# A change to a kernel

A Trainium2 kernel in Tile. Each change is traced through the code before it is run; then its result is given, and at the end why.

## The kernel

This version passes the check below. Parts that the changes do not touch are left out, as marked.

~~~python
from contextlib import ExitStack
import concourse.bass as bass
import concourse.tile as tile
from concourse import mybir
from concourse._compat import with_exitstack
from concourse.masks import make_identity
F32 = mybir.dt.float32
F32R = mybir.dt.float32r
AF = mybir.ActivationFunctionType
ALU = mybir.AluOpType
AX = mybir.AxisListType
P = 128
NH = 16
GH = 2
NG = NH // GH
PB = 2
# ... lines 17 to 19 left out
WARM = 24
PASSES = ((0, 0), (0, 1), (1, 0))
PRODUCTS = (
# ... lines 23 to 44 left out
):
    nc = tc.nc
    T, F = x.shape
    FC = F // P
    E = expert_b.shape[0]
    N = 512
    B = T // N
    NT = N // P
    KC = FC // 2
    VH = NH // 4
    VW = VH * P
    PSUM = bass.MemoryType.PSUM
# ... lines 57 to 64 stand in the diff
    ps_mm = pool(ctx, "ps_mm", 4, space=PSUM)
    ps_sc = pool(ctx, "ps_sc", 3, space=PSUM)
    ps_o = pool(ctx, "ps_o", 1, space=PSUM)
    def tok(b, t):
        return bass.ds(b * N + t * P, P)
    def split_hi(hi, src):
        nc.scalar.copy(hi, src)
    def split_lo(eng, lo, src, hi):
        eng.tensor_tensor(lo, src, hi.bitcast(F32), ALU.subtract)
    slopes = const.tile([P, NH], F32, tag="slopes", name="slopes")
    rb = const.tile([P, E], F32, tag="rb", name="rb")
    rw = const.tile([P, FC, E], F32, tag="rw", name="rw")
    nw = const.tile([P, NH], F32, tag="nw", name="nw")
    ident = const.tile([P, P], F32, tag="ident", name="ident")
# ... lines 79 to 92 stand in the diff
        for b in range(B) for h in range(NH)
    }
    def make_first():
        nc.gpsimd.memset(mhalf, -0.5)
        make_identity(nc, ident)
        nc.gpsimd.memset(ones, 1.0)
    def warm_up(n):
        ps = ps_o.tile([P, P], F32, tag="o", name="warm")
        for _ in range(n):
            nc.tensor.transpose(ps, ident, ident)
    def make_dist():
        nc.gpsimd.iota(
            dist[:, 0, :], pattern=[[-1, P]], base=0, channel_multiplier=1,
            allow_small_or_imprecise_dtypes=True,
        )
        nc.gpsimd.iota(
            dist[:, 1, :], pattern=[[-1, P]], base=-1, channel_multiplier=0,
# ... lines 110 to 123 stand in the diff
                d[:, 0, :], d[:, 0, :], pattern=[[1, P]],
# ... lines 125 to 145 stand in the diff
            dst, src, stats[b][:, t, 0:1], rstd[b][:, t : t + 1], ALU.subtract, ALU.mult
        )
    def rsqrt(dst, var, scale, eps, name):
        n = dst.shape[1]
        v = small.tile([P, NT], F32, tag="var", name=f"v_{name}")
        nc.vector.tensor_scalar(v[:, 0:n], var, scale, eps, ALU.mult, ALU.add)
        nc.gpsimd.tensor_tensor(dst, v[:, 0:n], mhalf[:, 0:n], ALU.pow)
    xts = {}
    def load_x(stage, b, t):
        xt = stage.tile([P, F], F32, tag="x", name=f"x_{b}_{t}")
        nc.sync.dma_start(out=xt, in_=x[tok(b, t), :])
        xts[b, t] = xt
    def layer_norm(b, t):
        xt = xts[b, t]
# ... lines 160 to 163 left out
        normalise(xt, xt, b, t)
    xfs = {}
    def transpose(stage, p, j, t):
        b = p * PB + j
        if j == 0:
            xfs[p, t] = stage.tile([P, PB, FC, P], F32, tag="xf", name=f"xf_{p}_{t}", bufs=2)
        pt = ps_sc.tile([P, FC, P], F32, tag="sc", name=f"pt_{b}_{t}")
# ... lines 171 to 198 stand in the diff
                ps, xfs[p, t][:, j, c, :], rw[:, c, :], start=(c == 0), stop=(c == FC - 1)
            )
        nc.vector.tensor_tensor(scores[b][:, t, :], ps, rb, ALU.add)
    def route(b):
        sc = scores[b]
        top = small.tile([P, NT], F32, tag="top", name=f"top_{b}")
        nc.vector.reduce_max(top, sc, axis=AX.X)
        nc.vector.tensor_tensor(sc, sc, top[:, :, None].to_broadcast([P, NT, E]), ALU.subtract)
        nc.scalar.activation(sc, sc, AF.Exp)
        den = small.tile([P, NT], F32, tag="den", name=f"den_{b}")
# ... lines 209 to 258 stand in the diff
            wa = wp.tile([P, 2, 2, w], F32R, tag="wa", name=f"wa_{n}")
            wb = wp.tile([P, 2, w], F32R, tag="wb", name=f"wb_{n}")
            ws = wp.tile([P, 2, 4, w], F32R, tag="ws", name=f"ws_{n}")
            self.of = {"A11": wa[:, :, 0], "A12": wa[:, :, 1], "A22": wb}
            self.of |= {f"S{i + 1}": ws[:, :, i] for i in range(4)}
            def part(w, src, eng):
                def do():
                    split_hi(w[:, 0], src)
                    split_lo(eng, w[:, 1], src, w[:, 0])
# ... lines 268 to 275 left out
    def unit(name, operands, c11, rest, after):
# ... lines 277 to 281 left out
        def add(dst, bank, what):
            nc.vector.tensor_tensor(dst, bank, what, ALU.add)
        for i, (wn, xn, k, first) in enumerate(PRODUCTS):
            if i < 3:
                banks[k] = ps_mm.tile([P, N], F32, tag="mm", name=f"u{k}_{name}")
            ps = banks[k]
            for c in range(KC):
                for n, (wi, xi) in enumerate(PASSES):
                    lhsT, rhs = operands(wn, xn, wi, xi, c)
                    nc.tensor.matmul(
                        ps, lhsT, rhs, start=(first and c == 0 and n == 0),
                        stop=(c == KC - 1 and n == len(PASSES) - 1),
                        skip_group_check=not first,
                    )
            if i == 0:
                nc.scalar.copy(temp("s1"), ps)
            elif i == 1:
                add(temp("a"), ps, s["s1"])
            elif i == 2:
                add(temp("e"), ps, s["a"])
# ... lines 302 to 312 stand in the diff
        sg = wk.tile([P, N], F32, tag="sg", name=f"sg_{name}")
        nc.scalar.activation(sg, src, AF.Sigmoid)
        nc.vector.tensor_tensor(dst, src, sg, ALU.mult)
    def v_weights(p, g, rawp, sump, wp):
        def loads(raw):
            r = raw.rearrange("p i k (c w) -> p i (k c) w", c=KC)
            per = VH // GH
            return [
                (r[:, i, :, bass.ts(j, GH * P)], w_v[(2 * g + i) * per + j])
# ... lines 322 to 340 stand in the diff
        def loads(raw):
            return [
                (raw[:, i].rearrange("p k w -> p (k w)"), w_head[hd, kind])
# ... lines 344 to 382 stand in the diff
    def chunks(a):
        return a.rearrange("p (c m) -> p c m", m=P)
    def scores_qk(b, h, attp):
        s, d = (b, h), dec[b // PB, h]
        q, k = chunks(qs[s]), chunks(ks[s])
        pa = ps_sc.tile([P, NT, P], F32, tag="sc", name=f"sa_{b}_{h}")
        for c in range(NT):
            nc.tensor.matmul(pa[:, c], k[:, c], q[:, c], start=True, stop=True)
        pk = ps_sc.tile([P, NT - 1, P], F32, tag="sc", name=f"kt_{b}_{h}")
        for c in range(NT - 1):
            nc.tensor.transpose(pk[:, c], k[:, c], ident)
        at[s] = attp.tile([P, NT, P], F32, tag="at", name=f"at_{b}_{h}")
        nc.vector.tensor_tensor(
            at[s], pa, d[:, 0, None, :].to_broadcast([P, NT, P]), ALU.mult
        )
        kd[s] = attp.tile([P, NT - 1, P], F32, tag="kd", name=f"kd_{b}_{h}")
        nc.scalar.activation(kd[s], pk, AF.Copy, scale=kdecay[:, h : h + 1])
        qd[s] = attp.tile([P, NT - 1, P], F32, tag="qd", name=f"qd_{b}_{h}")
        nc.gpsimd.tensor_tensor(
# ... lines 402 to 408 stand in the diff
        for c in range(NT - 1):
            nc.tensor.matmul(ps[:, c], kd[s][:, c], v_of(b, h, c), start=True, stop=True)
        r = attp.tile([P, NT - 1, P], F32, tag="st", name=f"st_{b}_{h}")
        nc.scalar.copy(r[:, 0], ps[:, 0])
        for c in range(1, NT - 1):
            nc.vector.scalar_tensor_tensor(
# ... lines 415 to 423 stand in the diff
            if c > 0:
                nc.tensor.matmul(o, st[s][:, c - 1], qd[s][:, c - 1], start=False, stop=True)
        y = attp.tile([P, N], F32, tag="y", name=f"y_{b}_{h}")
# ... lines 427 to 445 stand in the diff
            nc.tensor.matmul(
# ... lines 447 to 511 stand in the diff
                layer_norm(p * PB + j, t)
# ... lines 513 to 658 stand in the diff
    import concourse.tile as _tile
    from concourse import mybir as _mybir
    from concourse.bass_utils import run_bass_kernel_spmd as _run
    a = {k.split("_", 2)[2]: _np.asarray(v) for k, v in inputs.items()}
    x = a["hidden_states"]
    F = x.shape[-1]
    FC = F // P
    wr = a["w_qkv"].reshape(NH, 3, P, FC, P)
# ... lines 667 to 669 left out
    w_o = a["w_out"].reshape(F, NG, GH, P).transpose(1, 3, 2, 0)
# ... lines 671 to 683 left out
    args = [
        nc.dram_tensor(k, v.shape, _mybir.dt.from_np(v.dtype), kind="ExternalInput").ap()
        for k, v in arrays.items()
    ]
    T = arrays["in_x_dram"].shape[0]
    args.append(nc.dram_tensor("out_dram", (T, F), F32, kind="ExternalOutput").ap())
# ... lines 690 to 694 left out
~~~

## The check

Each version is built for the chip and then run in the instruction-level simulator with its race detector on. The run must end, and the outputs must be finite and agree with the reference within bounds. A version can fail by a data race, a semaphore race, a deadlock, NaN or inf, wrong values, a read of memory that it has not written, or a refusal by the build. The simulator fills memory that was never written with NaN and refuses most reads of bytes that still belong to an earlier tile. Tile gives a tile its slot at its first write; tiles of one tag take their slots in the order in which the code first writes them, while other ready work may be reordered; a deadlock over slots is found when the kernel is built.

## Change 1, to the kernel above

~~~diff
--- before.py
+++ after.py
@@ -57,8 +57,11 @@
     DRAM = bass.MemoryType.DRAM
     def pool(stack, name, bufs=1, **kw):
         return stack.enter_context(tc.tile_pool(name=name, bufs=bufs, **kw))
+    def left(stack, name, bufs=1):
+        return pool(stack, name, bufs, side="left", reuse_waits="tile")
+    def right(stack, name, bufs=1):
+        return pool(stack, name, bufs, side="right", reuse_waits="tile")
     const = pool(ctx, "const")
-    xb = pool(ctx, "xb")
     wk = pool(ctx, "wk", 2)
     small = pool(ctx, "small", 4)
     dram = pool(ctx, "dram", space=DRAM)
@@ -79,14 +82,18 @@
     ones = const.tile([P, 1], F32, tag="ones", name="ones")
     mhalf = const.tile([P, NT], F32, tag="mhalf", name="mhalf")
     dist = const.tile([P, 2, P], F32, tag="dist", name="dist")
-    left = const.tile([P, 1], F32, tag="left", name="left")
+    rest_of = const.tile([P, 1], F32, tag="rest_of", name="rest_of")
     kdecay = const.tile([P, NH], F32, tag="kdecay", name="kdecay")
     bdecay = const.tile([P, NH], F32, tag="bdecay", name="bdecay")
-    ebs = const.tile([P, 2, F], F32R, tag="ebs", name="ebs")
     decay_d = [dram.tile([P, 2, P], F32, tag=f"decay{h}", name=f"decay_{h}") for h in range(NH)]
     v_d = {
         (b, g): dram.tile([NT, P, VW], F32, tag=f"v{b}_{g}", name=f"v_{b}_{g}")
         for b in range(B) for g in range(NH // VH)
+    }
+    xf_d = [dram.tile([P, PB, FC, P], F32, tag=f"xf{t}", name=f"xf_{t}") for t in range(NT)]
+    wT_d = [dram.tile([P, NT, P], F32, tag=f"wT{b}", name=f"wTd_{b}") for b in range(B)]
+    blocks_d = {
+        n: dram.tile([P, 2, KC, N], F32, tag=f"b{n}", name=f"bd_{n}") for _, n, _, _ in PRODUCTS
     }
     y_d = {
         (b, h): dram.tile([P, N], F32, tag=f"y{b}_{h}", name=f"y_{b}_{h}")
@@ -110,14 +117,15 @@
             allow_small_or_imprecise_dtypes=True,
         )
         nc.gpsimd.iota(
-            left, pattern=[[0, 1]], base=1 - P, channel_multiplier=1,
+            rest_of, pattern=[[0, 1]], base=1 - P, channel_multiplier=1,
             allow_small_or_imprecise_dtypes=True,
         )
         nc.gpsimd.tensor_scalar(dist[:, 0, :], dist[:, 0, :], 0.0, None, ALU.min)
-    def make_decays(stage):
-        nc.scalar.activation(kdecay, slopes, AF.Exp, scale=left[:, 0:1])
-        nc.scalar.activation(bdecay, slopes, AF.Exp, scale=-float(P))
-        for h in range(NH):
+    def make_decays(stage, hs):
+        if hs[0] == 0:
+            nc.scalar.activation(kdecay, slopes, AF.Exp, scale=rest_of[:, 0:1])
+            nc.scalar.activation(bdecay, slopes, AF.Exp, scale=-float(P))
+        for h in hs:
             d = stage.tile([P, 2, P], F32, tag="mkdecay", name=f"mkdecay_{h}", bufs=2)
             nc.scalar.activation(d, dist, AF.Exp, scale=slopes[:, h : h + 1])
             nc.gpsimd.affine_select(
@@ -125,21 +133,21 @@
                 compare_op=ALU.is_ge, fill=0.0, base=0, channel_multiplier=-1,
             )
             nc.sync.dma_start(out=decay_d[h], in_=d)
-    def load_eb(stage):
-        raw = stage.tile([P, F], F32, tag="x", name="raw_eb")
-        nc.sync.dma_start(out=raw[0:E, :], in_=expert_b)
-        nc.sync.dma_start(out=raw[E : 2 * E, :], in_=expert_b)
-        split_hi(ebs[:, 0, :], raw)
-        split_lo(nc.gpsimd, ebs[:, 1, :], raw, ebs[:, 0, :])
     stats = [const.tile([P, NT, 2], F32, tag=f"stats{b}", name=f"stats{b}") for b in range(B)]
     rstd = [const.tile([P, NT], F32, tag=f"rstd{b}", name=f"rstd{b}") for b in range(B)]
     rms = [const.tile([P, NT], F32, tag=f"rms{b}", name=f"rms{b}") for b in range(B)]
     sumw = [const.tile([P, NT], F32, tag=f"sumw{b}", name=f"sumw{b}") for b in range(B)]
-    BN = ("B11", "B21", "B22")
-    TN = ("T1", "T2", "T3", "T4")
-    bsum = xb.tile([P, len(BN), 2, KC, N], F32R, tag="bsum", name="bsum")
-    tsum = xb.tile([P, len(TN), 2, KC, N], F32R, tag="tsum", name="tsum")
-    blocks = {n: bsum[:, i] for i, n in enumerate(BN)} | {n: tsum[:, i] for i, n in enumerate(TN)}
+    xb_stack = ExitStack()
+    XN = [n for _, n, _, _ in PRODUCTS]
+    NX = 3
+    xa = pool(ctx, "xa")
+    xb = left(xb_stack, "xb")
+    blocks = {}
+    def block(p, i, xpool, slot):
+        n = XN[i]
+        blocks[p, n] = xpool.tile([P, 2, KC, N], F32R, tag=f"x{slot}", name=f"blk_{n}_{p}")
+    def load_block(p, i):
+        nc.sync.dma_start(out=blocks[p, XN[i]].bitcast(F32), in_=blocks_d[XN[i]])
     scores, wT, sq = {}, {}, {}
     def normalise(dst, src, b, t):
         nc.vector.tensor_scalar(
@@ -171,28 +179,42 @@
         for c in range(FC):
             nc.tensor.transpose(pt[:, c, :], xts[b, t][:, bass.ts(c, P)], ident)
         nc.scalar.copy(xfs[p, t][:, j], pt)
-    def combine(stage, p, t):
-        xf = xfs[p, t]
-        b11, b12, b21, b22 = xf[:, 0, 0:KC], xf[:, 1, 0:KC], xf[:, 0, KC:], xf[:, 1, KC:]
-        s = stage.tile([P, len(TN), KC, P], F32, tag="ts", name=f"ts_{p}_{t}", bufs=1)
-        sub = lambda d, a, b: nc.vector.tensor_tensor(d, a, b, ALU.subtract)
+    def halves(xf):
+        return xf[:, 0, 0:KC], xf[:, 1, 0:KC], xf[:, 0, KC:], xf[:, 1, KC:]
+    def split_blocks(p, t, eng, srcs):
+        for n, src in srcs:
+            blk = blocks[p, n][:, :, :, bass.ts(t, P)]
+            split_hi(blk[:, 0], src)
+            split_lo(eng, blk[:, 1], src, blk[:, 0])
+    def combine(stage, p, t, eng):
+        b11, b12, b21, b22 = halves(xfs[p, t])
+        s = stage.tile([P, 4, KC, P], F32, tag="ts", name=f"ts_{p}_{t}_{len(xfs)}", bufs=1)
+        sub = lambda d, a, b: eng.tensor_tensor(d, a, b, ALU.subtract)
         sub(s[:, 0], b12, b11)
         sub(s[:, 1], b22, s[:, 0])
         sub(s[:, 2], b22, b12)
         sub(s[:, 3], b21, s[:, 1])
-        bt, tt = bsum[:, :, :, :, bass.ts(t, P)], tsum[:, :, :, :, bass.ts(t, P)]
-        first = xf[:, 0].rearrange("p (k c) m -> p k c m", c=KC)
-        for hi, lo, src in (
-            (bt[:, 0:2, 0], bt[:, 0:2, 1], first),
-            (tt[:, :, 0], tt[:, :, 1], s),
-            (bt[:, 2, 0], bt[:, 2, 1], b22),
-        ):
-            split_hi(hi, src)
-            split_lo(nc.vector, lo, src, hi)
-    def logits(p, j, t):
+        split_blocks(p, t, eng, (
+            ("B11", b11), ("T2", s[:, 1]), ("T1", s[:, 0]), ("B21", b21), ("T3", s[:, 2]),
+            ("B22", b22), ("T4", s[:, 3]),
+        ))
+    def plain(p, t, eng):
+        b11, b12, b21, b22 = halves(xfs[p, t])
+        split_blocks(p, t, eng, (("B11", b11), ("T1", b12), ("B21", b21), ("B22", b22)))
+    def save_xf(t):
+        nc.sync.dma_start(out=xf_d[t], in_=xfs[0, t])
+    def load_xf(stage, t):
+        xfs[0, t] = stage.tile([P, PB, FC, P], F32, tag="xf", name=f"xf_again_{t}", bufs=2)
+        nc.sync.dma_start(out=xfs[0, t], in_=xf_d[t])
+    def save_blocks(t):
+        for n in XN:
+            nc.sync.dma_start(
+                out=blocks_d[n][:, :, :, bass.ts(t, P)], in_=blocks[1, n][:, :, :, bass.ts(t, P)].bitcast(F32),
+            )
+    def logits(stage, p, j, t):
         b = p * PB + j
         if t == 0:
-            scores[b] = wk.tile([P, NT, E], F32, tag="scores", name=f"scores_{b}")
+            scores[b] = stage.tile([P, NT, E], F32, tag="scores", name=f"scores_{b}")
         ps = ps_sc.tile([P, E], F32, tag="sc", name=f"lg_{b}_{t}")
         for c in range(FC):
             nc.tensor.matmul(
@@ -209,50 +231,61 @@
         nc.vector.reduce_sum(den, sc, axis=AX.X)
         nc.vector.reciprocal(den, den)
         nc.vector.tensor_tensor(sc, sc, den[:, :, None].to_broadcast([P, NT, E]), ALU.mult)
-    def route_best(b):
+    def route_best(stage, b):
         sc = scores[b]
         best = small.tile([P, NT, TOP_K], F32, tag="best", name=f"best_{b}")
-        rest = wk.tile([P, NT, E], F32, tag="sg", name=f"rest_{b}")
+        rest = stage.tile([P, NT, E], F32, tag="rest", name=f"rest_{b}", bufs=1)
         for t in range(NT):
             nc.vector.max(best[:, t, :], sc[:, t, :])
             nc.vector.match_replace(rest[:, t, :], best[:, t, :], sc[:, t, :], 0.0)
         nc.vector.reduce_sum(sumw[b], best, axis=AX.X)
         nc.vector.tensor_tensor(sc, sc, rest, ALU.subtract)
-    def route_split(b):
+    def route_split(stage, b):
         sc = scores[b]
         hi = small.tile([P, NT, E], F32R, tag="whi", name=f"whi_{b}", bufs=1)
-        both = wk.tile([P, NT, 2, E], F32, tag="sg", name=f"wboth_{b}")
+        both = stage.tile([P, NT, 2, E], F32, tag="both", name=f"wboth_{b}", bufs=1)
         nc.vector.tensor_copy(hi, sc)
         nc.vector.tensor_copy(both[:, :, 0, :], hi.bitcast(F32))
         nc.vector.tensor_tensor(both[:, :, 1, :], sc, hi.bitcast(F32), ALU.subtract)
         wT[b] = both
-    def route_transpose(b):
+    def route_transpose(stage, b):
         both = wT[b]
         pw = ps_sc.tile([P, NT, P], F32, tag="sc", name=f"pw_{b}")
         for t in range(NT):
             nc.tensor.transpose(pw[:, t, :], both[:, t].rearrange("p a e -> p (a e)"), ident)
-        wT[b] = wk.tile([P, NT, P], F32R, tag="wT", name=f"wT_{b}")
-        nc.scalar.copy(wT[b], pw)
+        w = stage.tile([P, NT, P], F32R, tag="wT", name=f"wT_{b}", bufs=1)
+        nc.scalar.copy(w, pw)
+        nc.sync.dma_start(out=wT_d[b], in_=w.bitcast(F32))
     class Weights:
         def __init__(self, name, width, rawp, sump, wp, loads):
             self.name, self.width = name, width
             self.rawp, self.sump, self.wp, self.loads = rawp, sump, wp, loads
+            self.of = {}
         def load(self):
             w = self.width
             self.raw = self.rawp.tile([P, 2, 2, w], F32, tag="raw", name=f"raw_{self.name}")
             for dst, src in self.loads(self.raw):
                 nc.sync.dma_start(out=dst, in_=src)
-        def sums(self):
-            w, r = self.width, self.raw
-            s = self.sump.tile([P, 4, w], F32, tag="sum", name=f"sum_{self.name}")
-            self.sum = s
-            g = nc.gpsimd.tensor_tensor
-            return [
-                lambda: g(s[:, 0], r[:, 1, 0], r[:, 1, 1], ALU.add),
-                lambda: g(s[:, 1], s[:, 0], r[:, 0, 0], ALU.subtract),
-                lambda: g(s[:, 2], r[:, 0, 0], r[:, 1, 0], ALU.subtract),
-                lambda: g(s[:, 3], r[:, 0, 1], s[:, 1], ALU.subtract),
-            ]
+        def sum_of(self, i, eng):
+            r = self.raw
+            if i == 0:
+                self.sum = self.sump.tile([P, 4, self.width], F32, tag="sum", name=f"sum_{self.name}")
+            s = self.sum
+            a, b, op = (
+                (r[:, 1, 0], r[:, 1, 1], ALU.add),
+                (s[:, 0], r[:, 0, 0], ALU.subtract),
+                (r[:, 0, 0], r[:, 1, 0], ALU.subtract),
+                (r[:, 0, 1], s[:, 1], ALU.subtract),
+            )[i]
+            eng.tensor_tensor(s[:, i], a, b, op)
+        def place(self, n):
+            self.of[n] = self.wp.tile([P, 2, self.width], F32R, tag="w", name=f"w_{n}_{self.name}")
+        def split_one(self, n, eng):
+            src = self.sum[:, int(n[1]) - 1] if n[0] == "S" else self.raw[:, int(n[1]) - 1, int(n[2]) - 1]
+            if n not in self.of:
+                self.place(n)
+            split_hi(self.of[n][:, 0], src)
+            split_lo(eng, self.of[n][:, 1], src, self.of[n][:, 0])
         def splits(self, lo_engines):
             w, r, s, wp = self.width, self.raw, self.sum, self.wp
             n = self.name
@@ -302,11 +335,29 @@
             elif i == 3:
                 c11(ps)
             else:
-                dst, then = rest[i - 4]
+                dst, then = rest[i - 4]()
                 add(dst, ps, s["e" if i == 4 else "a"])
                 then(dst)
             for f in after[i]:
                 f()
+    def plain_unit(name, operands, sink, after):
+        for i in range(2):
+            ps = [ps_mm.tile([P, N], F32, tag="mm", name=f"d{i}{j}_{name}") for j in range(2)]
+            for k in range(2):
+                for j in range(2):
+                    xn = (("B11", "T1"), ("B21", "B22"))[k][j]
+                    for c in range(KC):
+                        for n, (wi, xi) in enumerate(PASSES):
+                            lhsT, rhs = operands(f"A{i + 1}{k + 1}", xn, wi, xi, c)
+                            nc.tensor.matmul(
+                                ps[j], lhsT, rhs, start=(k == 0 and c == 0 and n == 0),
+                                stop=(k == 1 and c == KC - 1 and n == len(PASSES) - 1),
+                            )
+                    if k == 1:
+                        sink(i, j, ps[j])
+                for fs in after[3 * i + k :][: 1 if k == 0 else 2 + i]:
+                    for f in fs:
+                        f()
     def nothing():
         return [[] for _ in PRODUCTS]
     def silu_of(dst, src, name):
@@ -322,19 +373,22 @@
                 for i in range(2) for j in range(per)
             ]
         return Weights(f"v_{p}_{g}", KC * VW, rawp, sump, wp, loads)
-    def v_unit(p, g, t, w, outp, after):
+    def v_unit(p, g, t, w, outp, after, direct=False):
         name = f"v_{p}_{g}_{t}"
         def operands(wn, xn, wi, xi, c):
-            return blocks[xn][:, xi, c, bass.ts(t, P)], w.of[wn][:, wi, bass.ts(c, VW)]
+            return blocks[p, xn][:, xi, c, bass.ts(t, P)], w.of[wn][:, wi, bass.ts(c, VW)]
         def sink(i, j):
             dst = outp.tile([P, VW], F32, tag="vout", name=f"vo{i}{j}_{name}")
             def then(src):
                 silu_of(dst, src, f"{i}{j}_{name}")
                 nc.sync.dma_start(out=v_d[p * PB + j, 2 * g + i][t], in_=dst)
             return dst, then
+        if direct:
+            plain_unit(name, operands, lambda i, j, ps: sink(i, j)[1](ps), after)
+            return
         unit(
             name, operands, lambda ps: sink(0, 0)[1](ps),
-            [sink(1, 1), sink(0, 1), sink(1, 0)], after,
+            [lambda: sink(1, 1), lambda: sink(0, 1), lambda: sink(1, 0)], after,
         )
     qs, ks, gts, vin, dec, at, kd, qd, st = ({} for _ in range(9))
     def head_weights(p, name, a, b, pools):
@@ -344,39 +398,44 @@
                 for i, (hd, kind) in enumerate((a, b))
             ]
         return Weights(f"{name}_{p}", KC * P, *pools, loads)
-    def head_operands(w):
+    def head_operands(p, w):
         def operands(wn, xn, wi, xi, c):
-            return w.of[wn][:, wi, bass.ts(c, P)], blocks[xn][:, xi, c]
+            return w.of[wn][:, wi, bass.ts(c, P)], blocks[p, xn][:, xi, c]
         return operands
     def qk_unit(p, h, w, attp, after):
         b0 = p * PB
-        for j in range(PB):
-            qs[b0 + j, h] = attp.tile([P, N], F32, tag="q", name=f"q_{b0 + j}_{h}", bufs=4)
-            ks[b0 + j, h] = attp.tile([P, N], F32, tag="k", name=f"k_{b0 + j}_{h}", bufs=4)
-        s = lambda d, k: (d, lambda src: silu_of(d, src, f"{k}_{p}_{h}"))
+        def sink(to, tag, j):
+            def make():
+                dst = attp.tile([P, N], F32, tag=tag, name=f"{tag}_{b0 + j}_{h}", bufs=3)
+                to[b0 + j, h] = dst
+                return dst, lambda src: silu_of(dst, src, f"{tag}{j}_{p}_{h}")
+            return make
         unit(
-            f"qk_{p}_{h}", head_operands(w),
-            lambda ps: silu_of(qs[b0, h], ps, f"q0_{p}_{h}"),
-            [s(ks[b0 + 1, h], "k1"), s(qs[b0 + 1, h], "q1"), s(ks[b0, h], "k0")], after,
+            f"qk_{p}_{h}", head_operands(p, w), lambda ps: sink(qs, "q", 0)()[1](ps),
+            [sink(ks, "k", 1), sink(qs, "q", 1), sink(ks, "k", 0)], after,
         )
     def gate_unit(p, g, w, attp, after):
         b0, h = p * PB, g * GH
-        for j in range(PB):
-            for i in range(GH):
-                gts[b0 + j, h + i] = attp.tile([P, N], F32, tag="gate", name=f"gt_{b0 + j}_{h + i}", bufs=6)
-        s = lambda d: (d, lambda src: nc.scalar.activation(d, src, AF.Sigmoid))
+        def sink(j, i):
+            def make():
+                if (b0, h) not in gts:
+                    for i2 in range(GH):
+                        for j2 in range(PB):
+                            s = (b0 + j2, h + i2)
+                            gts[s] = attp.tile([P, N], F32, tag="gate", name="gt_%d_%d" % s, bufs=6)
+                dst = gts[b0 + j, h + i]
+                return dst, lambda src: nc.scalar.activation(dst, src, AF.Sigmoid)
+            return make
         unit(
-            f"g_{p}_{g}", head_operands(w),
-            lambda ps: nc.scalar.activation(gts[b0, h], ps, AF.Sigmoid),
-            [s(gts[b0 + 1, h + 1]), s(gts[b0 + 1, h]), s(gts[b0, h + 1])], after,
+            f"g_{p}_{g}", head_operands(p, w), lambda ps: sink(0, 0)()[1](ps),
+            [sink(1, 1), sink(1, 0), sink(0, 1)], after,
         )
-    def load_v(p, g, attp):
-        for j in range(PB):
+    def load_v(p, h, attp):
+        for j in reversed(range(PB)):
             b = p * PB + j
-            vin[b, g] = attp.tile([P, NT, GH * P], F32, tag="vin", name=f"vin_{b}_{g}", bufs=4)
-            per = VH // GH
-            src = v_d[b, g // per].rearrange("t p w -> p t w")
-            nc.sync.dma_start(out=vin[b, g], in_=src[:, :, bass.ts(g % per, GH * P)])
+            vin[b, h] = attp.tile([P, NT, P], F32, tag="vin", name=f"vin_{b}_{h}", bufs=5)
+            src = v_d[b, h // VH].rearrange("t p w -> p t w")
+            nc.sync.dma_start(out=vin[b, h], in_=src[:, :, bass.ts(h % VH, P)])
     def load_decay(p, h, attp):
         dec[p, h] = attp.tile([P, 2, P], F32, tag="dec", name=f"dec_{p}_{h}", bufs=3)
         nc.sync.dma_start(out=dec[p, h], in_=decay_d[h])
@@ -402,7 +461,7 @@
             qd[s], q[:, 1:], d[:, 1, None, :].to_broadcast([P, NT - 1, P]), ALU.mult
         )
     def v_of(b, h, c):
-        return vin[b, h // GH][:, c, bass.ts(h % GH, P)]
+        return vin[b, h][:, c]
     def states(b, h, attp):
         s = (b, h)
         ps = ps_sc.tile([P, NT - 1, P], F32, tag="sc", name=f"ss_{b}_{h}")
@@ -415,9 +474,9 @@
                 r[:, c], r[:, c - 1], bdecay[:, h : h + 1], ps[:, c], ALU.mult, ALU.add
             )
         st[s] = r
-    def attend(b, h, attp):
+    def attend(b, h, attp, psum=(ps_o, "o")):
         s = (b, h)
-        po = ps_o.tile([P, N], F32, tag="o", name=f"o_{b}_{h}")
+        po = psum[0].tile([P, N], F32, tag=psum[1], name=f"o_{b}_{h}")
         for c in range(NT):
             o = chunks(po)[:, c]
             nc.tensor.matmul(o, v_of(b, h, c), at[s][:, c], start=True, stop=(c == 0))
@@ -427,19 +486,19 @@
         nc.vector.scalar_tensor_tensor(y, po, nw[:, h : h + 1], gts[s], ALU.mult, ALU.mult)
         nc.sync.dma_start(out=y_d[s], in_=y)
         if h == 0:
-            sq[b] = wk.tile([P, N], F32, tag="sqs", name=f"sqs_{b}")
+            sq[b] = attp.tile([P, N], F32, tag="sqs", name=f"sqs_{b}")
             nc.scalar.activation(sq[b], po, AF.Square)
         else:
-            s1 = wk.tile([P, N], F32, tag="sqt", name=f"sq_{b}_{h}", bufs=1)
+            s1 = attp.tile([P, N], F32, tag="sqt", name=f"sq_{b}_{h}", bufs=1)
             nc.scalar.activation(s1, po, AF.Square)
             nc.gpsimd.tensor_tensor(sq[b], sq[b], s1, ALU.add)
     def attention(p, h, attp):
         b0, b1 = p * PB, p * PB + 1
         f = lambda g, b: [lambda: g(b, h, attp)]
-        return [
-            [], f(scores_qk, b1), f(scores_qk, b0), f(states, b1), f(states, b0),
-            f(attend, b1), f(attend, b0),
+        now = [
+            [], f(scores_qk, b1), f(scores_qk, b0), f(states, b1), f(states, b0), f(attend, b1), [],
         ]
+        return now, f(attend, b0)
     def sum_squares(b):
         ps = ps_sc.tile([P, NT], F32, tag="sc", name=f"ssq_{b}")
         for t in range(NT):
@@ -447,65 +506,62 @@
                 ps[:, t : t + 1], sq[b][:, bass.ts(t, P)], ones, start=True, stop=True
             )
         rsqrt(rms[b], ps, 1.0 / (NH * P), RMS_EPS, f"rms{b}")
-    gates = {}
+    gates, ebs = {}, []
+    def load_eb(outp):
+        raw = outp.tile([P, F], F32, tag="x", name="raw_eb")
+        nc.sync.dma_start(out=raw[0:E, :], in_=expert_b)
+        nc.sync.dma_start(out=raw[E : 2 * E, :], in_=expert_b)
+        ebs.append(outp.tile([P, 2, F], F32R, tag="ebs", name="ebs", bufs=1))
+        split_hi(ebs[0][:, 0, :], raw)
+        split_lo(nc.gpsimd, ebs[0][:, 1, :], raw, ebs[0][:, 0, :])
+    def load_wT(b, outp):
+        wT[b] = outp.tile([P, NT, P], F32R, tag="wT", name=f"wTin_{b}", bufs=2)
+        nc.sync.dma_start(out=wT[b].bitcast(F32), in_=wT_d[b])
     def ffn(b, t, outp):
-        u = outp.tile([P, F], F32, tag="u", name=f"u_{b}_{t}", bufs=NT)
+        u = outp.tile([P, F], F32, tag="u", name=f"u_{b}_{t}")
         normalise(u, xts[b, t], b, t)
         pu = ps_sc.tile([P, F], F32, tag="sc", name=f"pu_{b}_{t}")
         for i in range(2):
-            nc.tensor.matmul(pu, wT[b][:, t, :], ebs[:, i, :], start=(i == 0), stop=(i == 1))
+            nc.tensor.matmul(pu, wT[b][:, t, :], ebs[0][:, i, :], start=(i == 0), stop=(i == 1))
         nc.vector.scalar_tensor_tensor(u, u, sumw[b][:, t : t + 1], pu, ALU.mult, ALU.add)
         sg = wk.tile([P, F], F32, tag="sg", name=f"sgu_{b}_{t}")
         nc.scalar.activation(sg, u, AF.Sigmoid)
         nc.gpsimd.tensor_tensor(u, u, sg, ALU.mult)
         gates[b, t] = u
-    def o_load(b, h, op):
+    wos = {}
+    def load_y(b, h, op):
         y = op.tile([P, N], F32, tag="yin", name=f"yin_{b}_{h}")
         nc.sync.dma_start(out=y, in_=y_d[b, h])
-        w = op.tile([P, F], F32, tag="woin", name=f"woin_{b}_{h}")
-        nc.sync.dma_start(out=w, in_=w_o[h // GH][:, h % GH, :])
-        return y, w
-    def o_split(b, h, op, loaded):
-        y, w = loaded
+        return y
+    def split_y(b, h, op, y):
         yr = op.tile([P, 2, N], F32R, tag="yr", name=f"yr_{b}_{h}")
         split_hi(yr[:, 0], y)
         split_lo(nc.vector, yr[:, 1], y, yr[:, 0])
-        wr = op.tile([P, 2, F], F32R, tag="wr", name=f"wr_{b}_{h}")
+        return yr
+    def load_wo(h, op):
+        w = op.tile([P, F], F32, tag="woin", name=f"woin_{h}")
+        nc.sync.dma_start(out=w, in_=w_o[h // GH][:, h % GH, :])
+        return w
+    def split_wo(h, wop, w):
+        wr = wop.tile([P, 2, F], F32R, tag=f"wr{h}", name=f"wr_{h}", bufs=1)
         split_hi(wr[:, 0], w)
         split_lo(nc.gpsimd, wr[:, 1], w, wr[:, 0])
-        return yr, wr
+        wos[h] = wr
     def finish(b, t, ps):
         u, xt = gates[b, t], xts[b, t]
+        last = b == B - 1
         nc.vector.scalar_tensor_tensor(u, ps, rms[b][:, t : t + 1], u, ALU.mult, ALU.mult)
-        nc.gpsimd.tensor_tensor(u, u, xt, ALU.add)
-        nc.sync.dma_start(out=out[tok(b, t), :], in_=u)
-    def o_head(pos, h, parts, t):
-        yr, wr = parts
+        (nc.vector if last else nc.gpsimd).tensor_tensor(u, u, xt, ALU.add)
+        (nc.scalar if last and t % 2 else nc.sync).dma_start(out=out[tok(b, t), :], in_=u)
+    def o_head(pos, h, yr, t):
         for n, (wi, yi) in enumerate(PASSES):
             nc.tensor.matmul(
-                pos[t], yr[:, yi, bass.ts(t, P)], wr[:, wi],
+                pos[t], yr[:, yi, bass.ts(t, P)], wos[h][:, wi],
                 start=(h == 0 and n == 0), stop=(h == NH - 1 and n == len(PASSES) - 1),
             )
-    AHEAD = 2
-    def o_phase(b, op, loaded, between, following):
-        pos = [ps_mm.tile([P, F], F32, tag="mm", name=f"po_{b}_{t}") for t in range(NT)]
-        parts = {0: o_split(b, 0, op, loaded.pop(0))}
-        for h in range(NH):
-            if h + AHEAD < NH:
-                loaded.append(o_load(b, h + AHEAD, op))
-            elif following is not None:
-                loaded.append(o_load(following, h + AHEAD - NH, op))
-            if h + 1 < NH:
-                parts[h + 1] = o_split(b, h + 1, op, loaded.pop(0))
-            if h == 1:
-                sum_squares(b)
-            mine = parts.pop(h)
-            for t in range(NT):
-                o_head(pos, h, mine, t)
-                if h == NH - 1:
-                    finish(b, t, pos[t])
-            for f in between[h]:
-                f()
+    NP = B // PB
+    NV = NH // VH // 2
+    NP_FIRST = 2
     def prepare(stage, p, t):
         def norms():
             for j in range(PB):
@@ -513,146 +569,227 @@
         def turn():
             for j in range(PB):
                 transpose(stage, p, j, t)
-        def rest():
-            combine(stage, p, t)
+            if p == 0:
+                save_xf(t)
+        def sums():
+            if p == 0 and t < NP_FIRST:
+                plain(p, t, nc.vector if t == 0 else nc.gpsimd)
+            else:
+                combine(stage, p, t, nc.gpsimd)
+        def route_logits():
             for j in range(PB):
-                logits(p, j, t)
-        return [norms, turn, rest]
+                logits(stage, p, j, t)
+        return [norms, turn, sums, route_logits]
+    def h_units(p, stack):
+        if "raw" not in hpools:
+            hpools.update({n: right(stack, f"h{n}", k) for n, k in (("raw", 2), ("sum", 1), ("w", 2))})
+        pools = hpools.values()
+        units = []
+        for g in range(NG):
+            units.append(("g", g, head_weights(p, f"g{g}", (g * GH, 2), (g * GH + 1, 2), pools)))
+            for h in range(g * GH, g * GH + GH):
+                units.append(("qk", h, head_weights(p, f"qk{h}", (h, 0), (h, 1), pools)))
+        return units
+    hpools = {}
+    def weight_steps(w, after):
+        for i in range(4):
+            after[i // 2].append(lambda i=i: w.sum_of(i, nc.gpsimd))
+        def split(i):
+            if i == 0:
+                w.parts = w.splits((nc.gpsimd,) * 4)
+            w.parts[i]()
+        for i in range(4):
+            after[2 + i].append(lambda i=i: split(i))
     def load_pair(stage, p, t):
         for j in range(PB):
             load_x(stage, p * PB + j, t)
-    def routing(b):
-        return [lambda: route(b), lambda: route_best(b), lambda: route_split(b), lambda: route_transpose(b)]
-    NV = NH // VH // 2
-    def v_phase(p, before, then_open):
-        pass
-    prev = None
-    for p in range(B // PB):
-        vw_stack, vs_stack = ExitStack(), ExitStack()
-        vwp = pool(vw_stack, f"vw{p}", side="right", reuse_waits="tile")
-        stage = pool(vs_stack, f"stage{p}", 4, reuse_waits="tile")
-        vrp = pool(vs_stack, f"vraw{p}", reuse_waits="tile")
-        vsp = pool(vs_stack, f"vsum{p}", reuse_waits="tile")
-        vout = pool(vw_stack, f"vout{p}", 3, side="right", reuse_waits="tile")
-        w = v_weights(p, 0, vrp, vsp, vwp)
-        w.load()
-        if p == 0:
-            load_pair(stage, 0, 0)
-            nc.scalar.dma_start(out=slopes, in_=slope.to_broadcast([P, NH]))
-            nc.sync.dma_start(out=rw, in_=router_w)
-            nc.sync.dma_start(out=rb, in_=router_b.to_broadcast([P, E]))
-            nc.sync.dma_start(out=nw, in_=norm_w)
-            load_pair(stage, 0, 1)
-            make_first()
-            warm_up(WARM)
-            steps = prepare(stage, p, 0)
-        sums, lows = w.sums(), (nc.gpsimd,) * 4
-        splits = w.splits(lows)
-        if p == 0:
-            steps[0]()
-        splits[0]()
-        for f in sums:
-            f()
-        if p == 0:
-            steps[1]()
-            steps[2]()
-        for f in splits[1:]:
-            f()
-        for g in range(NV):
+    hw_stack, ha_stack, o_stack = ExitStack(), ExitStack(), ExitStack()
+    vw_stack, vs_stack = ExitStack(), ExitStack()
+    stage = right(vs_stack, "stage", 4)
+    rawp, sump = right(vs_stack, "vraw"), right(vs_stack, "vsum")
+    vwp, vout = left(vw_stack, "vw", 8), left(vw_stack, "vout", 3)
+    ws = [v_weights(0, g, rawp, sump, vwp) for g in range(NV)]
+    load_pair(stage, 0, 0)
+    ws[0].load()
+    load_pair(stage, 0, 1)
+    nc.scalar.dma_start(out=slopes, in_=slope.to_broadcast([P, NH]))
+    nc.scalar.dma_start(out=rw, in_=router_w)
+    nc.scalar.dma_start(out=rb, in_=router_b.to_broadcast([P, E]))
+    nc.scalar.dma_start(out=nw, in_=norm_w)
+    make_first()
+    warm_up(WARM)
+    for i, n in enumerate(XN):
+        block(0, i, xa if i < NX else xb, i)
+        blocks[1, n] = blocks[0, n]
+    for n in ["A21"] + [n for n, _, _, _ in PRODUCTS]:
+        ws[0].place(n)
+    steps = prepare(stage, 0, 0)
+    steps[0]()
+    ws[0].split_one("A11", nc.vector)
+    steps[1]()
+    ws[0].split_one("A12", nc.gpsimd)
+    steps[2]()
+    ws[0].split_one("A21", nc.vector)
+    ws[0].split_one("A22", nc.gpsimd)
+    steps[3]()
+    tiles = [(p, t) for p in range(NP) for t in range(NT)]
+    again = [(p, t) for p in reversed(range(NP)) for t in range(NT)]
+    n1 = len(tiles)
+    for k, (p, t) in enumerate(tiles + again):
+        g, after = k // n1, nothing()
+        if k + 1 < n1:
+            if k + 2 < n1:
+                after[0].append(lambda k=k: load_pair(stage, *tiles[k + 2]))
+            p1, t1 = tiles[k + 1]
+            for i, f in zip((0, 2, 3, 5), prepare(stage, p1, t1)):
+                after[i].append(f)
+        if k < NP_FIRST:
+            for i in range(2 * k, 2 * k + 2):
+                after[2 * (i % 2)].append(lambda i=i: ws[0].sum_of(i, nc.gpsimd))
+            for i, n in enumerate((("S1", "S2"), ("S3", "S4"))[k]):
+                after[2 * i + 1].append(lambda n=n: ws[0].split_one(n, nc.gpsimd))
+        if k == n1 // 2:
+            after[0].append(make_dist)
+            ws[1].load()
+        if n1 - 3 <= k < n1 - 1:
+            for i in range(2):
+                n = 2 * (k - n1 + 3) + i
+                after[2 * i + 1].append(lambda n=n, i=i: ws[1].sum_of(n, nc.vector if i else nc.gpsimd))
+        if k == n1 - 1:
+            order = [n for n, _, _, _ in PRODUCTS]
+            for i, n in enumerate(order):
+                eng = nc.gpsimd if i % 2 else nc.vector
+                after[max(i - 1, 0)].append(lambda n=n, eng=eng: ws[1].split_one(n, eng))
+        if n1 <= k < n1 + NT:
+            after[0].append(lambda t=t: save_blocks(t))
+            after[1].append(lambda t=t: load_xf(stage, t))
+            hs = range(4 * t, 4 * t + 4)
+            after[3].append(lambda hs=hs: make_decays(stage, hs))
+        if n1 < k <= n1 + NT:
+            after[2].append(lambda t=k - n1 - 1: combine(stage, 0, t, nc.gpsimd))
+        if 0 <= k - 6 < 2 * B:
+            b, half = divmod(k - 6, 2)
+            for i, f in enumerate(((route, route_best), (route_split, route_transpose))[half]):
+                a = (b,) if f is route else (stage, b)
+                after[4 * i + 1].append(lambda f=f, a=a: f(*a))
+        if k == 2 * n1 - 1:
+            vs_stack.close()
+            todo = [(p, *u) for p in range(NP) for u in h_units(p, hw_stack)]
+            todo[0][3].load()
+            todo[1][3].load()
+            weight_steps(todo[0][3], after)
+        v_unit(p, g, t, ws[g], vout, after, k < NP_FIRST)
+    vw_stack.close()
+    attp = right(ha_stack, "att", 2)
+    xc = None
+    parts, ys, ow = [], [], []
+    load_v(0, 0, attp)
+    load_decay(0, 0, attp)
+    pending, later = None, []
+    nu = len(todo) // NP
+    for i, (p, kind, n, w) in enumerate(todo):
+        after = nothing()
+        after[0] += later
+        later = []
+        if i + 2 < len(todo):
+            todo[i + 2][3].load()
+        if i + 1 < len(todo):
+            weight_steps(todo[i + 1][3], after)
+        if pending is not None:
+            now, later = attention(*pending, attp)
+            for j, fs in enumerate(now):
+                after[j] += fs
+            if pending[1] == NH - 1:
+                later += [lambda b=b: sum_squares(b) for b in range(PB)]
+            pending = None
+        if nu - len(XN) + NX <= i < nu:
+            if xc is None:
+                xc = right(ha_stack, "xc")
+            m = i - (nu - len(XN) + NX)
+            block(1, m, xc, m)
+            load_block(1, m)
+        if i == nu - 1:
+            for m in range(NX):
+                def again(m=m):
+                    block(1, len(XN) - NX + m, xa, m)
+                    load_block(1, len(XN) - NX + m)
+                after[m].append(again)
+        if i == nu:
+            xb_stack.close()
+            op = left(o_stack, "o", 2)
+        if i == len(todo) - 1:
+            for h in range(2):
+                ys.append(load_y(0, h, op))
+                ow.append(load_wo(h, op))
+            after[6].append(lambda: parts.append(split_y(0, 0, op, ys.pop(0))))
+            after[6].append(lambda: split_wo(0, op, ow.pop(0)))
+        if kind == "g":
+            gate_unit(p, n, w, attp, after)
+        else:
+            qk_unit(p, n, w, attp, after)
+            pending = (p, n)
+            if n + 1 < NH or p + 1 < NP:
+                nxt = (p, n + 1) if n + 1 < NH else (p + 1, 0)
+                load_v(*nxt, attp)
+                load_decay(*nxt, attp)
+    b1, b0 = B - 1, B - 2
+    hl = NH - 1
+    last_steps = [
+        [lambda: scores_qk(b1, hl, attp), lambda: scores_qk(b0, hl, attp)],
+        [lambda: states(b1, hl, attp), lambda: states(b0, hl, attp)],
+        [lambda: attend(b1, hl, attp), lambda: attend(b0, hl, attp, (ps_sc, "sc"))],
+        [lambda: sum_squares(b0), lambda: sum_squares(b1)],
+    ]
+    late_stack = ExitStack()
+    late = None
+    steps = [(b, h) for b in range(B) for h in range(NH)]
+    TAIL = 3
+    pos = {}
+    for f in later:
+        f()
+    for i, (b, h) in enumerate(steps):
+        last = b == B - 1
+        if i == len(last_steps) - 1:
+            ha_stack.close()
+            hw_stack.close()
+            late = right(late_stack, "late", 5)
+            load_eb(late)
+        if i + 2 < len(steps):
+            b2, h2 = steps[i + 2]
+            ys.append(load_y(b2, h2, late or op))
+            if b2 == 0:
+                ow.append(load_wo(h2, late or op))
+        if i + 1 < len(steps):
+            b2, h2 = steps[i + 1]
+            parts.append(split_y(b2, h2, late or op, ys.pop(0)))
+            if b2 == 0:
+                split_wo(h2, op if h2 < 4 else late, ow.pop(0))
+        if h == 0:
             for t in range(NT):
-                after = nothing()
-                if p == 0 and g == 0 and t + 1 < NT:
-                    if t + 2 < NT:
-                        after[0].append(lambda t=t: load_pair(stage, p, t + 2))
-                    for i, f in zip((0, 3, 6), prepare(stage, p, t + 1)):
-                        after[i].append(f)
-                if p == 0 and g == 1 and t == 0:
-                    after[0].append(make_dist)
-                    after[1].append(lambda: load_eb(stage))
-                    after[2].append(lambda: make_decays(stage))
-                if g == 1 and t in (1, 2):
-                    for i, f in zip((0, 1, 2, 4), routing(p * PB + t - 1)):
-                        after[i].append(f)
-                if g + 1 < NV and t == NT - 1:
-                    nxt = v_weights(p, g + 1, vrp, vsp, vwp)
-                    nxt.load()
-                    for i, f in zip((1, 2, 3, 4), nxt.sums()):
-                        after[i].append(f)
-                v_unit(p, g, t, w, vout, after)
-            if g + 1 < NV:
-                for f in nxt.splits(lows):
-                    f()
-                w = nxt
-        vs_stack.close()
-        vw_stack.close()
-        hw_stack, ha_stack = ExitStack(), ExitStack()
-        wpools = [
-            pool(hw_stack, f"h{n}{p}", bufs, reuse_waits="tile")
-            for n, bufs in (("raw", 2), ("sum", 2), ("w", 2))
-        ]
-        attp = pool(ha_stack, f"att{p}", 2, side="right", reuse_waits="tile")
-        todo = []
-        for g in range(NG):
-            todo.append(("g", g, head_weights(p, f"g{g}", (g * GH, 2), (g * GH + 1, 2), wpools)))
-            for h in range(g * GH, g * GH + GH):
-                todo.append(("qk", h, head_weights(p, f"qk{h}", (h, 0), (h, 1), wpools)))
-        lows = (nc.gpsimd, nc.gpsimd, nc.gpsimd, nc.gpsimd)
-        for i in range(2):
-            todo[i][2].load()
-        for f in todo[0][2].sums() + todo[0][2].splits(lows):
-            f()
-        load_v(p, 0, attp)
-        load_decay(p, 0, attp)
-        pending = None
-        for i, (kind, n, w) in enumerate(todo):
-            after = nothing()
-            if i + 2 < len(todo):
-                todo[i + 2][2].load()
-            if i + 1 < len(todo):
-                nxt = todo[i + 1][2]
-                sums = nxt.sums()
-                after[0] += sums[0:2]
-                after[1] += sums[2:4]
-                for j, f in zip((2, 3, 4, 5), nxt.splits(lows)):
-                    after[j].append(f)
-            if pending is not None:
-                for j, fs in enumerate(attention(p, pending, attp)):
-                    after[j] += fs
-                pending = None
-            if kind == "g":
-                gate_unit(p, n, w, attp, after)
-                if n + 1 < NG:
-                    load_v(p, n + 1, attp)
-            else:
-                qk_unit(p, n, w, attp, after)
-                pending = n
-                if n + 1 < NH:
-                    load_decay(p, n + 1, attp)
-        hw_stack.close()
-        o_stack = ExitStack()
-        op = pool(o_stack, f"o{p}", 3, reuse_waits="tile")
-        ostage = pool(o_stack, f"ostage{p}", 5, reuse_waits="tile")
-        b0 = p * PB
-        for fs in attention(p, pending, attp):
-            for f in fs:
+                pos[t] = ps_mm.tile([P, F], F32, tag="mm", name=f"po_{b}_{t}")
+        if not last or h < NH - TAIL:
+            yr = parts.pop(0)
+            for t in range(NT):
+                o_head(pos, h, yr, t)
+                if h == NH - 1:
+                    finish(b, t, pos[t])
+        elif h == NH - 1:
+            for t in range(NT):
+                for k, yr in enumerate(parts):
+                    o_head(pos, NH - TAIL + k, yr, t)
+                finish(b, t, pos[t])
+        if i < len(last_steps):
+            for f in last_steps[i]:
                 f()
-        ha_stack.close()
-        loaded = [o_load(b0, h, op) for h in range(AHEAD)]
-        for j in range(PB):
-            b = b0 + j
-            between = [[] for _ in range(NH)]
-            for t in range(NT):
-                between[t].append(lambda t=t, b=b: load_x(ostage, b, t))
-                between[4 + 2 * t].append(lambda t=t, b=b: ffn(b, t, op))
-            o_phase(b, op, loaded, between, b + 1 if j + 1 < PB else None)
-        if p + 1 < B // PB:
-            with ExitStack() as pstack:
-                nstage = pool(pstack, f"nstage{p}", 4, reuse_waits="tile")
-                for t in range(NT):
-                    load_pair(nstage, p + 1, t)
-                    for f in prepare(nstage, p + 1, t):
-                        f()
-        o_stack.close()
+        if late is not None:
+            if h == 3:
+                load_wT(b, late)
+            if 3 <= h and h % 2 and (h - 3) // 2 < NT:
+                load_x(late, b, (h - 3) // 2)
+            if 6 <= h and h % 2 == 0 and (h - 6) // 2 < NT:
+                ffn(b, (h - 6) // 2, late)
+    late_stack.close()
+    o_stack.close()
 def kernel(**inputs):
     import numpy as _np
     import concourse.bacc as _bacc
~~~

### Trace

1. The diff in order.
   - Pool helpers `left`/`right` are added. `xb` becomes a stacked pool beside `xa`.
   - `const` loses `ebs` and renames `left` to `rest_of`. DRAM tiles `xf_d`, `wT_d`, `blocks_d` are new.
   - The blocks become seven tiles `x{slot}`. `combine` is split up; `plain`, `save_xf`, `load_xf`, `save_blocks` are new.
   - Router tiles move to `stage`.
   - `Weights` gains `sum_of`, `place`, `split_one`. `plain_unit` is new.
   - Sinks become lazy; q/k use 3 slots; `vin` is per head with 5.
   - `sqs`/`sqt` move to `attp`, and `attend` can take a bank of `ps_sc`.
   - The output phase keeps `wos` for all batches. The driver becomes one v phase, one head phase over both pairs, and one output phase.

2. Shapes. `pu` [P,F] in one bank and two `expert_b` copies filling 128 rows suggest F=512, FC=4, KC=2, E=64. With B=4: NP=2, n1=8, NV=2.

3. Do `plain_unit` and its data agree? For k=0,1, `plain` writes B11, b12 (as T1), B21, B22 into slice t. The unit adds A_i1·B_1j and A_i2·B_2j into separate banks with `start` only at k=0, c=0, n=0. A21 is split before the unit. The slices of `after` are 0; 1,2; 3; 4,5,6, so none is lost. Tile 2's `combine` runs in unit 1's `after[3]`, before the first Strassen unit, k=2.

4. Weight slots: `vw` has 8 of tag `w`, and ws[0] takes A21 plus seven. S1..S4 are split in units 0 and 1. At k=7, `ws[1].split_one` for product 0 can take A21's slot, last read at k=1. Product i for i≥1 is issued in `after[i-1]`, after the matmuls of product i-1 that release a slot. No circle of slots.

5. Does block aliasing lose data? `blocks[1, n] = blocks[0, n]`.
   - First trip: p=1, t=0 is written in unit k=3, after p=0's unit 0 read slice 0.
   - Middle: k=8..11 reads p=1 slice t and saves it in `after[0]`. `combine(0,t)` overwrites it at k=9+t, `after[2]`, from `xf_again`. Two `xf` slots cover `load_xf(t+1)` beside tile t.
   - Last: `combine(0,3)` is at k=12 and unit k=15 reads it.

   The slices are written before being read.

6. Routing at k=6..13 needs logits. Batches 0 and 1 end at k=2, batches 2 and 3 at k=6, and batch 2's route is at k=10. Four `scores` slots suffice. `vs_stack.close()` at k=15 follows every stage use: the last combine is at k=12 and the last route step at k=13.

7. Reload for pair 1: nu=24. Units 20..23 load XN[0..3] into `xc`. At unit 23, `after[m]` puts XN[4+m] in `xa` slot m after product m read it. All are present at unit 24. `xb` closes at unit 24, after its last reader. `blocks_d` was filled at k=8..11.

8. Attention slots. `vin`: after qk h, live are at most (b0,h-1), both of h and both of h+1: five for five. `gate`: two old and four new make six; h0's deferred `attend(b0)` runs in the gate unit's `after[0]`, before product 3 writes. q/k: old ones are read at `after[1]` and `after[2]`, new ones written from product 3, so three suffice. `at`: the deferred attend is at `after[0]`, before the new scores. `sqs`: batches 0 and 1 are summed in unit 25's `after[0]`; batch 3 begins in unit 26 and batch 2 in unit 27.

9. Space, as differences, because the temp tags of `unit` are left out. Old output phase, in KiB: ebs 4, blocks 56, `wk` extras 12, `op` 44, `ostage` 10, att 64, sum 190 beyond the common part. New v phase: blocks 56, `vw` 64, `vout` 6, `stage` 31, `vraw` 16, `vsum` 16, sum 189. New head phase with `xc`: 56+32+40+60 = 188. Late: `op` 32 and `late` 116 with `xa` 24 = 172. None exceeds the peak that already fitted.

10. Does an access follow a pool's close? At i=3 `ha_stack.close()` runs and `late` opens; the end of that trip runs `last_steps[3]`, `sum_squares(b0)` and `sum_squares(b1)`. These read `sq[b]`, now an `attp` tile. So the matmuls are traced after the close, while `load_eb(late)`, `load_y` and `split_wo(4)` write tiles that may cover those bytes. Everything depends on when the release is fixed. Releases are generated per tile after tracing and depend on all accessors, so the late matmuls count among them. Then a late tile over `sq` waits for the squares' matmuls.

11. Does that wait make a circle? The squares' matmuls need `sq` (a Pool add from trip 2), `ones` and a `ps_sc` slot. The o_head before them at h=3 uses `op`'s `wr3` and a `yr` split at i=2. Neither needs `late`. No circle shows in the printed dependencies. Whether the builder itself rejects a tile of a closed pool is not shown, so this place stays open as a risk.

12. Output phase: `pos` takes all four `mm` banks, and the last `attend(b0)` uses `ps_sc`. `wr0..3` sit in `op`, `wr4..15` in `late`, one slot each, `wr0` split in the last head unit and the others during b=0, and kept. For b=3, h=13,14 only split; at h=15 three parts remain, matching TAIL=3, with `start` at h=0 and `stop` at h=15. Five `x` and five `u` slots cover NT=4. `rms` for batches 2 and 3 is written at i=3, before their finish.

13. Operands: Pool reads only SBUF in the new sums and splits, and the DMAs are SBUF and DRAM with equal widths. F32R tiles reloaded by DMA through `bitcast(F32)` carry bits that were already rounded when saved. The Trainium skill does not say that this is refused.

14. Weighing: arithmetic, slots, lifetimes and banks close. The riskiest new access is the read of `sq` after `ha_stack.close()`, ordered only by a release that depends on all accessors. If that did not cover it, that read and a later tile's write of those bytes would be unordered, and the first failure would be a data race. The forecast leans to a pass, with that doubt kept.

Verdict before the run: it passes the check (chance of passing: 62 in 100).

### Result

The version passed the check.

## Why change 1 passed

A near version deadlocked:

~~~text
DeadlockException: Deadlock detected!
Tile q_3_1_5932 (needed by I-6046, InstTensorTensor from kernel.py::316) is waiting for a slot of tag 'q' of pool 'att' (bufs=3); all of that tag's slots are held by q_2_0_5805, q_2_1_5930, q_3_0_5807.
Tile o_2_0_6097 (needed by I-6098, InstMatmult from kernel.py::476) is waiting for a slot of tag 'o' of pool 'ps_o' (bufs=1); all of that tag's slots are held by o_3_0_6052.
If the tiles on a line above must be live at the same time, raise bufs= for their tag or give some of them another tag.
  line 821, in kernel: with _tile.TileContext(nc) as tc:
~~~

From that version to this one (the hunks that bear on the fault; 3 others are left out):

~~~diff
--- before.py
+++ after.py
@@ -728,9 +734,9 @@
                 load_decay(*nxt, attp)
     b1, b0 = B - 1, B - 2
-    h = NH - 1
+    hl = NH - 1
     last_steps = [
-        [lambda: scores_qk(b1, h, attp), lambda: scores_qk(b0, h, attp)],
-        [lambda: states(b1, h, attp), lambda: states(b0, h, attp)],
-        [lambda: attend(b1, h, attp), lambda: attend(b0, h, attp, (ps_sc, "sc"))],
+        [lambda: scores_qk(b1, hl, attp), lambda: scores_qk(b0, hl, attp)],
+        [lambda: states(b1, hl, attp), lambda: states(b0, hl, attp)],
+        [lambda: attend(b1, hl, attp), lambda: attend(b0, hl, attp, (ps_sc, "sc"))],
         [lambda: sum_squares(b0), lambda: sum_squares(b1)],
     ]
~~~

The deferred calls in `last_steps` are the fragile place: the lambdas look up their head only when they run, inside `for i, (b, h) in enumerate(steps)`. The passing kernel binds `hl = NH - 1`, a name no loop rebinds, so they use head 15.

The near version wrote `h = NH - 1` and captured `h`. By trip 0 the loop has rebound it to 0, so `scores_qk(b1, h, attp)` and `scores_qk(b0, h, attp)` read `qs[3, 0]` and `qs[2, 0]`. Those tiles must then live from pair 1's first head into the output phase. Tag `q` has `bufs=3`; q_3_0, q_2_0 and q_2_1 hold all three, and q_3_1 waits, exactly as the message lists. The late reads come after that write in the traced order, and their matmuls write `sc` tiles, which take their slots behind those of the scores that read q_3_1, so the slots cannot be freed.

The second line, o_2_0 waiting for o_3_0, is likely a consequence: the `y` operation that reads o_3_0 is a Vector instruction traced after the blocked Vector add I-6046.

The deciding rule comes from the code, Python's late binding, together with the stated rule that a tile holds its slot until all its accessors are done. With `hl`, q and k of the previous head are last read in `after[1]` and `after[2]`, before product 3 writes new ones.

On a chip. No chip run of this version is shown, and a pass in the simulator leaves that open.

The trace in hindsight. The forecast was right. Step 8 carried most of it: three q/k slots suffice because the old tiles are read at `after[1]` and `after[2]` before product 3. It assumed that no later reader exists; the trace never checked which head the `last_steps` lambdas use, so the line `hl = NH - 1` went unexamined. Step 9's sums recount to 190, 189, 188 and 172. The pass settles, for build and simulator, the doubts of step 10 and step 11 about reading `sq[b]` after `ha_stack.close()`, and step 13's doubt about reloading F32R tiles through `bitcast(F32)`. Step 2's shapes were inferred, and step 9 left out the temp tags.

To carry over. When calls are deferred in lambdas and run inside a later loop, check that every captured name still has its intended value there. A rebound index can give an old tile a late reader and pin its slot.
